# Quantised graph convolution, eight-head graph attention and a dense output network

A Trainium2 kernel in Tile, and a series of changes to it. Each change is traced through the code, then its result is given.

The kernel takes 26 row tiles of 128 nodes through a quantised linear layer, an adjacency product with normalisation, eight-head graph attention and a dense network. For each row tile `heads` computes the per-head features, splits them into high and low parts and stores them to DRAM; the last two row tiles also write their own rows straight into `f_even` and `dw`. In the attention stage each of the thirty-two attends runs 26 steps: the vector engine writes a `sel` tile (four slots), up to seven matmuls add it into `accs`, and the generator `all_edges` interleaves mask products into the single `mps` slot. The scalar engine expands masks into `mf` tiles and empties the PSUM sums. Slot releases and tracked dependencies give the data order, and `queue_behind` and `tc.issue_after` add scheduling edges where the stages overlap.

## The inputs

The reference program's inputs, by name, type and shape:

~~~text
x: float32 [3327, 1024]
adj: float32 [3327, 3327]
L0_gnn_adj_scaling_factor: float32 []
L0_gnn_weight: float32 [1024, 1024]
L0_gnn_wgt_alpha: float32 []
L0_gnn_act_alpha: float32 []
L0_gnn_act_alpha2: float32 []
L1_gnn_W: float32 [8, 1024, 64]
L1_gnn_a1: float32 [8, 64]
L1_gnn_a2: float32 [8, 64]
L1_gnn_W1: float32 [256, 512]
L1_gnn_b1: float32 [256]
L1_gnn_W2: float32 [256, 256]
L1_gnn_b2: float32 [256]
L1_gnn_W3: float32 [512, 256]
L1_gnn_b3: float32 [512]
L1_gnn_W4: float32 [1024, 512]
L1_gnn_b4: float32 [1024]
~~~

## The kernel

This version passes the check below. Parts that the changes do not touch are left out, as marked.

~~~python
from contextlib import ExitStack, nullcontext
import concourse.bass as bass
import concourse.tile as tile
from concourse import mybir
from concourse._compat import with_exitstack
from concourse.masks import make_identity
F32 = mybir.dt.float32
BF16 = mybir.dt.bfloat16
F32R = mybir.dt.float32r
U8 = mybir.dt.uint8
U16 = mybir.dt.uint16
I8 = mybir.dt.int8
AF = mybir.ActivationFunctionType
ALU = mybir.AluOpType
AX = mybir.AxisListType
PSUM = bass.MemoryType.PSUM
DRAM = bass.MemoryType.DRAM
P = 128
N = 3327
T = (N + P - 1) // P
NP = T * P
TH = T // 2
F = 1024
KF = F // P
FC = F // 512
NH = 8
HD = 64
EMB = NH * HD
HC = HD + 1
HW = 4 * HC
NPAIR = NH // 2
D1, D2, D3 = 256, 256, 512
EPS = 1e-5
SLOPE = 0.2
ROUND = 12582912.0
QA = 15.0
QW = 7.0
SUBS = [range(0, 7), range(7, 13), range(13, 20), range(20, 26)]
PARTS = SUBS
BATCHES = {12: 0, T - 3: 13}
GT = 2
def rows_of(t):
    return min(P, N - t * P)
def row_pieces(t):
    n = rows_of(t)
    m = n - n % 16
    return [r for r in (slice(0, m), slice(m, n)) if r.stop > r.start]
# ... lines 48 to 71 left out
):
    nc = tc.nc
    const = ctx.enter_context(tc.tile_pool(name="const", bufs=1))
    dram = ctx.enter_context(tc.tile_pool(name="dram", bufs=1, space=DRAM))
    small = ctx.enter_context(tc.tile_pool(name="small", bufs=4))
    ident = const.tile([P, P], F32, name="ident")
    make_identity(nc, ident)
    ident_b = const.tile([P, P], BF16, name="ident_b")
    nc.vector.tensor_copy(ident_b, ident)
    x1_d = dram.tile([NP, F], F32, name="x1_d")
    mask_d = dram.tile([T, P, T, P], U8, name="mask_d")
    feat_d = dram.tile([T, NH, P, HW], F32, name="feat_d")
    dsum_d = dram.tile([T, NPAIR, P, HW], F32, name="dsum_d")
    src_d = [dram.tile([NH, len(sub) * P], F32, name=f"src_d{i}") for i, sub in enumerate(SUBS)]
    enc_d = dram.tile([2, NP, EMB], U16, name="enc_d")
    const.tile([P, 112], F32, name="gap")
    ndst = const.tile([P, T, NH], F32, name="ndst")
    srcs = const.tile([P, T, NH], F32, name="srcs")
    ratio = const.tile([P, T, NH], F32, name="ratio")
    def reciprocal(t, name):
        r = const.tile([P, 1], F32, name=name)
        tc.keep_in_program_order(nc.vector.reciprocal(r, t))
        return r
    def scaled(t, c, name):
        r = const.tile([P, 1], F32, name=name)
        nc.gpsimd.tensor_scalar(r, t, c, None, ALU.mult)
        return r
    def load_rows(dst, ap, t):
        if rows_of(t) < P:
            nc.gpsimd.memset(dst, 0.0)
        for r in row_pieces(t):
            nc.sync.dma_start(dst[r], ap[t * P + r.start : t * P + r.stop, :])
    def half_inverse(v, tag, pin=lambda ins: ins):
        s, r, q = (small.tile([P, 1], F32, tag=tag + c, name=tag + c) for c in "srq")
        pin(nc.scalar.activation(s, v, AF.Sqrt))
        pin(nc.vector.reciprocal(r, s))
        pin(nc.vector.scalar_tensor_tensor(q, v, r, s, ALU.mult, ALU.add))
        pin(nc.vector.reciprocal(r, q))
        return r
    def normalised(dst, src):
        stats = small.tile([P, FC, 6], F32, tag="stats", name="stats")
        for c in range(FC):
            nc.vector.bn_stats(stats[:, c, :], src[:, c * 512 : (c + 1) * 512])
        mv = small.tile([P, 2], F32, tag="mv", name="mv")
        nc.vector.bn_aggr(mv, stats.rearrange("p c s -> p (c s)"))
        ins = nc.vector.tensor_scalar(dst, src, mv[:, 0:1], 0.0, ALU.subtract, ALU.max)
        v = small.tile([P, 1], F32, tag="lnv", name="lnv")
        nc.vector.tensor_scalar(v, mv[:, 1:2], EPS, None, ALU.add)
        return ins, v
    def queue_behind(ins, other):
        tc.add_manual_dep(
            ins.ins,
            other.ins.name,
            mybir.DependencyInfo(mybir.DependencyClass.NoSync, mybir.DependencyReason.DATA),
            reason="queue_behind",
        )
    def halves_of_words(words):
        return words.bitcast(U16).rearrange("p (n two) -> p two n", two=2)
    def large(stack, name, shape, dtype=F32):
        pool = tc.tile_pool(name=name, bufs=1, side="right", reuse_waits="tile")
        return stack.enter_context(pool).tile(shape, dtype, name=name)
    with tc.tile_pool(name="at", bufs=2, reuse_waits="tile") as atp:
        turned = None
        def adjacency(t, js, mk, turned):
            nj = len(js)
            r = slice(js[0], js[0] + nj)
            at = atp.tile([P, 7, P], F32, tag="at", name="at", bufs=3)[:, :nj]
            if mk is None:
                mk = atp.tile([P, T, P], U8, tag="mk", name="mk")
# ... lines 141 to 144 left out
            hi = atp.tile([P, 7, P], F32R, tag="hi", name="hi")[:, :nj]
# ... lines 146 to 148 left out
            lo = atp.tile([P, 7, P], F32R, tag="lo", name="lo")[:, :nj]
# ... lines 150 to 158 left out
        def adjacencies():
            for t in range(T):
                mk = None
                for js in PARTS:
                    hi, lo, mk = adjacency(t, js, mk, turned)
                    yield hi, lo
# ... lines 165 to 167 left out
        with tc.tile_pool(name="s1", bufs=2, reuse_waits="tile") as s1, tc.tile_pool(
            name="s1_mm", bufs=3, space=PSUM, reuse_waits="tile"
        ) as mm_ps, tc.tile_pool(name="s1_tp", bufs=2, space=PSUM, reuse_waits="tile") as tp_ps:
            ones = s1.tile([P, P], F32, name="ones", bufs=1)
            nc.gpsimd.memset(ones, 1.0)
            nth = s1.tile([P, P], F32, name="nth", bufs=1)
            nc.gpsimd.memset(nth, 1.0 / P)
            w_int = s1.tile([P, KF, F], BF16, name="w_int", bufs=1)
            w_stats = s1.tile([P, 2 + 4 * (KF - 2), 3], F32, name="w_stats", bufs=1)
            def pin(ins):
                tc.keep_in_program_order(ins)
            def small_ps(name):
                return mm_ps.tile([P, F], F32, tag="mm", name=name)
            row = const.tile([1, 4], F32, name="row")
# ... lines 182 to 184 left out
            def load(t0):
                xs = s1.tile([P, GT, F], F32, name="xs", bufs=3)
                for q in range(GT):
                    rows[t0 + q] = xs[:, q]
                return lambda q: load_rows(xs[:, q], x, t0 + q)
            def load_pair(t0):
                part = load(t0)
                for q in range(GT):
                    part(q)
            rows, stats, mvs, xbs, xqs, xqts, tps, mms = ({} for _ in range(8))
            def half_stats(t, c):
                if c == 0:
                    stats[t] = s1.tile([P, FC, 6], F32, name="stats1", bufs=4)
                pin(nc.vector.bn_stats(stats[t][:, c, :], rows[t][:, c * 512 : (c + 1) * 512]))
            def aggregate(t):
                if t // GT not in mvs:
                    mvs[t // GT] = s1.tile([P, GT, 2], F32, name="mv", bufs=3)
                d = mvs[t // GT][:, t % GT]
                pin(nc.vector.bn_aggr(d, stats.pop(t).rearrange("p c s -> p (c s)")))
            def measure(t):
                for c in range(FC):
                    half_stats(t, c)
                aggregate(t)
            def measure_on_scalar(mean, squares, src, name):
                junk = s1.tile([P, F], BF16, tag="xq", name="junk", bufs=3)
                total, nmean = (s1.tile([P, 1], F32, name=name + c, bufs=1) for c in "tm")
# ... lines 211 to 214 left out
                junk = s1.tile([P, F], BF16, tag="xq", name="junk", bufs=3)
                pin(nc.scalar.activation(junk, src, AF.Square, bias=nmean, accum_out=squares))
                yield
            def normaliser(p, engine=nc.gpsimd):
                v, s, r, q, nb = (
                    small.tile([P, GT], F32, tag=f"l0{c}", name=f"l0{c}") for c in "vsrqb"
                )
                mv = mvs.pop(p)
                def own(ins):
                    if engine is nc.vector:
                        pin(ins)
# ... lines 226 to 242 left out
            def to_bytes(t):
                rs, nb = ready.pop(t)
                xbs[t] = s1.tile([P, F], U8, name="xb")
                pin(nc.scalar.activation(xbs[t], rows.pop(t), AF.Relu, bias=nb, scale=rs))
            def by_tensor(t):
                return t % 3 == 0 or t in (1, 2, 4)
            def quantise(t, engine=nc.vector):
                xq = xqs[t] = s1.tile([P, F], BF16, name="xq", bufs=3)
                pin(engine.tensor_scalar(xq, xbs.pop(t), QA, None, ALU.min))
                xqts[t] = s1.tile([P, KF, P], BF16, name="xqt", bufs=4)
                if not by_tensor(t):
                    nc.sync.dma_start_transpose(xqts[t], xqs.pop(t))
            def transpose(t):
                tps[t] = tp_ps.tile([P, KF, P], BF16, name="tp")
                xq = xqs.pop(t)
                for k in range(KF):
                    pin(nc.tensor.transpose(tps[t][:, k, :], xq[:, k * P : (k + 1) * P], ident_b))
            def transposed(t):
                pin(nc.scalar.copy(xqts[t], tps.pop(t)))
            def product(t, c, k):
                if c == 0 and k == 0:
                    mms[t] = mm_ps.tile([P, F], F32, tag="mm", name="mm")
# ... lines 265 to 270 left out
                if c == FC - 1 and k == KF - 1:
                    del xqts[t]
            def products(t, c):
                for k in range(KF):
                    product(t, c, k)
            sbs = {}
            def support_bytes(t):
                sbs[t] = s1.tile([P, F], U8, tag="sb", name="sb", bufs=3)
                pin(nc.scalar.activation(sbs[t], mms.pop(t), AF.Relu, scale=to_s))
            def support(t, engine=nc.vector):
                pin(engine.tensor_scalar(s_int[t], sbs.pop(t), QA, None, ALU.min))
# ... lines 282 to 289 left out
            BY_ACT = (0, 3)
# ... lines 291 to 296 left out
            def weight_statistics(k):
                at = len(BY_ACT) + 4 * (k - sum(k > b for b in BY_ACT))
                for c in range(FC):
                    d = w_stats[:, at + 2 * c : at + 2 * c + 2].rearrange("p n s -> p (n s)")
                    pin(nc.vector.bn_stats(d, w[:, k, c * 512 : (c + 1) * 512]))
            def scale_and_bias(r, mean, factor, tag):
                b = small.tile([P, 1], F32, name=tag + "b", bufs=1)
                pin(nc.vector.tensor_scalar(r, r, factor, None, ALU.mult))
                pin(nc.vector.scalar_tensor_tensor(b, mean, -1.0, r, ALU.mult, ALU.mult))
                return r, b
            measure(0)
            mv0 = mvs[0][:, 0]
            every = const.tile([P, 4], F32, name="every")
# ... lines 310 to 314 left out
            to_q = const.tile([P, 1], F32, name="to_q")
# ... lines 316 to 331 left out
            to_s = const.tile([P, 1], F32, name="to_s")
# ... lines 333 to 340 left out
            w_mv = small.tile([P, 2], F32, name="w_mv")
# ... lines 342 to 345 left out
            dev = small.tile([P, 1], F32, name="w_dev")
# ... lines 347 to 350 left out
            mean = small.tile([P, 1], F32, name="w_mean")
            pin(nc.vector.tensor_copy(mean, ps[:, 0:1]))
            half_stats(1, 1)
            mvs[0] = s1.tile([P, GT, 2], F32, name="mv", bufs=3)
            aggregate(1)
            unbiased = F * F / (F * F - 1.0)
            sw, rw, qw, var = (small.tile([P, 1], F32, name=f"w{c}", bufs=1) for c in "srqv")
            pin(nc.scalar.activation(sw, ps2[:, 0:1], AF.Sqrt, scale=unbiased))
            pin(nc.vector.tensor_scalar(var, ps2[:, 0:1], unbiased, None, ALU.mult))
            v1, s1_, r1, q1 = (small.tile([P, 1], F32, name=f"x1{c}", bufs=1) for c in "vsrq")
# ... lines 361 to 368 left out
            def round_weight(c, k, engine=nc.scalar):
                r = slice(c * 512, (c + 1) * 512)
                wb = wbs[c, k] = s1.tile([P, 512], I8, name="wb", bufs=8)
                if engine is nc.vector:
                    pin(nc.vector.tensor_scalar(wb, w[:, k, r], mean, w_rs, ALU.subtract, ALU.mult))
                else:
                    pin(nc.scalar.activation(wb, w[:, k, r], AF.Identity, bias=w_nb, scale=w_rs))
            def clamp_weight(c, k, engine=nc.gpsimd):
                r = slice(c * 512, (c + 1) * 512)
                pin(engine.tensor_scalar(w_int[:, k, r], wbs.pop((c, k)), QW, -QW, ALU.min, ALU.max))
            def first(i):
                if i == 0:
                    pin(nc.vector.reciprocal(r1, s1_))
                elif i == 1:
                    pin(nc.vector.scalar_tensor_tensor(q1, v1, r1, s1_, ALU.mult, ALU.add))
                elif i == 2:
                    pin(nc.vector.reciprocal(r1, q1))
                else:
                    ready[1] = scale_and_bias(r1, mv1[:, 0:1], to_q, "x1")
            norms = {}
            def norm(p):
                if p not in norms:
                    norms[p] = normaliser(p, nc.vector)
                next(norms[p])
            def bytes_of(t):
                to_bytes(t)
                if t % 2:
                    load_pair(t + 5)
            ORDER = """
# ... lines 398 to 427 left out
            V = nc.vector
# ... lines 429 to 485 left out
        with tc.tile_pool(name="wh", bufs=1, reuse_waits="tile") as whp, tc.tile_pool(
            name="s2", bufs=2, reuse_waits="tile"
        ) as s2, tc.tile_pool(name="mm", bufs=2, space=PSUM, reuse_waits="tile") as mm_ps, tc.tile_pool(
            name="s2_wh", bufs=2, space=PSUM, reuse_waits="tile"
        ) as wh_ps, tc.tile_pool(name="s2_sp", bufs=1, space=PSUM, reuse_waits="tile") as sp_ps, tc.tile_pool(
            name="s2_last", bufs=1, space=PSUM, reuse_waits="tile"
        ) as last_ps:
            whead = whp.tile([P, KF, EMB], F32, name="whead")
            a1_t = whp.tile([P, EMB], F32, name="a1_t")
            a2_t = whp.tile([P, EMB], F32, name="a2_t")
            def transposed_by_dma(y):
                ht = s2.tile([P, KF, P], F32, name="ht", bufs=1)
                parts = []
                for c in range(FC):
                    yh = s2.tile([P, 2, 512], U16, name="yh", bufs=2)
                    nc.scalar.copy(yh, halves_of_words(y[:, c * 512 : (c + 1) * 512]))
                    yht = s2.tile([P, KF, P], U16, name="yht", bufs=2)
# ... lines 503 to 512 left out
            def transposed_by_tensor(y):
                ht = s2.tile([P, KF, P], F32, name="ht", bufs=1)
                ends, copies = [], []
                for g in range(KF // 4):
                    tp = last_ps.tile([P, 4, P], F32, tag="last", name="tp2")
                    turns = [
                        nc.tensor.transpose(tp[:, q, :], y[:, (4 * g + q) * P : (4 * g + q + 1) * P], ident)
                        for q in range(4)
                    ]
                    ends.append((turns[0], turns[-1]))
                    copies.append(nc.scalar.copy(ht[:, 4 * g : 4 * g + 4, :], tp))
                return ht, ends, copies
            def heads(t, ht, r, own=None):
                if t == T - 1:
                    whm = last_ps.tile([P, EMB], F32, tag="last", name="whm")
                else:
                    whm = wh_ps.tile([P, EMB], F32, name="whm")
                of_k, products, own_lows, own_ups = [], [], [], []
                for k in range(KF):
                    ins = nc.tensor.matmul(
                        whm, ht[:, k, :], whead[:, k, :], start=(k == 0), stop=(k == KF - 1)
                    )
                    of_k.append(ins)
                    if k == 0 and t < T - 1:
                        tc.keep_in_program_order(ins)
                wht = s2.tile([P, EMB], F32, name="wht", bufs=1)
                ins = taken = nc.scalar.activation(wht, whm, AF.Copy, scale=r)
                if t < T - 2:
                    tc.keep_in_program_order(ins)
                src = srcs[:, t]
                dst = small.tile([P, NH], F32, name="dst")
                for a_t, e in ((a1_t, src), (a2_t, dst)):
                    prod = s2.tile([P, EMB], F32, name="prod", bufs=1)
                    products.append(nc.vector.tensor_tensor(prod, wht, a_t, ALU.mult))
                    nc.vector.tensor_reduce(
                        e, prod.rearrange("p (h d) -> p h d", d=HD), AX.X, ALU.add
                    )
                nc.vector.tensor_scalar(ndst[:, t], dst, -1.0, None, ALU.mult)
                powers = [nc.scalar.activation(ratio[:, t], src, AF.Exp, scale=1.0 - SLOPE)]
                if t in BATCHES:
                    sp = sp_ps.tile([P, EMB], F32, name="sp")
                    first = BATCHES[t]
                    n = (t + 1 - first) * NH
                    nc.tensor.transpose(
                        sp[:n, :P], srcs[:, first : t + 1].rearrange("p t h -> p (t h)"), ident
                    )
                    srct = s2.tile([P, P], F32, name="srct")
                    nc.scalar.copy(srct[:n], sp[:n, :P])
                    for u in range(first, t + 1):
                        d, sub = next((d, sub) for d, sub in zip(src_d, SUBS) if u in sub)
# ... lines 563 to 566 left out
                ft = s2.tile([P, NH, 2, HC], F32, name="ft", bufs=1)
                wh3 = wht.rearrange("p (h d) -> p h d", d=HD)
                for q, slope in enumerate((1.0, SLOPE)):
                    powers.append(nc.scalar.activation(ft[:, :, q, HD], dst, AF.Exp, scale=slope))
                    scaled = nc.vector.tensor_tensor(
                        ft[:, :, q, :HD], wh3, ft[:, :, q, HD:].to_broadcast([P, NH, HD]), ALU.mult
                    )
                fw = s2.tile([P, NH, 2, 2 * HC], F32R, name="fw", bufs=1)
                f2 = ft.rearrange("p h q c -> p h (q c)")
                if own is not None:
                    parts = [dst[:, t].rearrange("p (q c) -> p q c", q=2) for dst in own]
                    ups = parts[0][:, 0], parts[1][:, 0].rearrange("p (e c) -> p e c", e=2)
                    downs = parts[0][:, 1], parts[1][:, 1].rearrange("p (e c) -> p e c", e=2)
                    values = f2[:, 0], ft[:, :2, 1]
                    for up, value in zip(ups, values):
                        own_ups.append(nc.scalar.copy(up, value))
                    for up, down, value in zip(ups, downs, values):
                        own_lows.append(nc.vector.tensor_tensor(down, value, up.bitcast(F32), ALU.subtract))
                highs = nc.scalar.copy(fw[:, :, 0], f2)
                lows = nc.vector.tensor_tensor(fw[:, :, 1], f2, fw[:, :, 0].bitcast(F32), ALU.subtract)
                dw = s2.tile([P, NPAIR, 2, 2, HC], F32R, name="dw", bufs=1)
                for q in range(2):
                    nc.scalar.copy(
                        dw[:, :, q],
                        fw[:, :, q, HC:].bitcast(F32).rearrange("p (g e) c -> p g e c", e=2),
                    )
                nc.gpsimd.dma_start(
# ... lines 594 to 596 left out
                nc.gpsimd.dma_start(
                    dsum_d[t].rearrange("g p c -> p g c"),
                    dw.bitcast(F32).rearrange("p g q e c -> p g (q e c)"),
                )
                return of_k, products, lows, powers, scaled, own_lows, own_ups, highs, taken
            before = None
            for t in range(T):
                xt = s2.tile([P, F], F32, name="xt2")
                with tc.issue_after(turned.ins) if turned is not None else nullcontext():
                    load_rows(xt, x, t)
                mm = mm_ps.tile([P, F], F32, tag="mm", name="mm2")
                for js in PARTS:
                    hi, lo = part
                    part = next(columns, None)
                    if js is PARTS[-1] and before is not None and t < T - 1:
                        heads(*before)
                    for q, j in enumerate(js):
                        for which in (hi, lo):
                            for c in range(FC):
                                nc.tensor.matmul(
                                    mm[:, c * 512 : (c + 1) * 512],
                                    which[:, q, :],
                                    s_int[j][:, c * 512 : (c + 1) * 512],
                                    start=(j == 0 and which is hi),
                                    stop=(j == T - 1 and which is lo),
                                )
                if t == 0:
# ... lines 624 to 629 left out
                y = s2.tile([P, F], F32, name="y", bufs=1)
# ... lines 631 to 639 left out
                ht, turned = transposed_by_dma(y)
                before = t, ht, r
            supp.close()
            wide = ctx.enter_context(ExitStack())
            xs = large(wide, "xs", [P, 7, 2, 2 * HC])
            masks = [None, large(wide, "mask1", [P, 6, T, P], U8)]
            early = ExitStack()
            dw = large(early, "dw", [P, T, HW], F32R)
            f_even = large(early, "f_even", [P, T, HW], F32R)
            masks[0] = large(early, "mask0", [P, 7, T, P], U8)
            kept = large(early, "kept", [P, 2, 2 * HC])
            of_k, products, lows, powers, scaled, own_lows, _, _, taken = heads(*before, own=(f_even, dw))
            queue_behind(products[0], lacking)
            queue_behind(taken, lacking)
            ht, turns, copies = transposed_by_tensor(y)
            queue_behind(turns[0][0], of_k[-1])
            queue_behind(copies[0], taken)
            queue_behind(powers[0], copies[-1])
            last = heads(T - 1, ht, r, own=(f_even, dw))
            queue_behind(last[1][0], lows)
    halves = [(SUBS[0], SUBS[1]), (SUBS[2], SUBS[3])]
    units = [(c, g) for c in range(2) for g in range(NPAIR)]
    attends = [(c, g, e, si) for c, g in units for e in range(2) for si in range(2)]
    STEPS = 4 * T
    EDGE = 13 * T
    FIRST = 7
    START = T - 2
    YOUNG = 9
    FRONT = 6
    LATE = 62
    LAST = 14
    with tc.tile_pool(name="srow0", bufs=1, reuse_waits="tile") as srow0, tc.tile_pool(
        name="sel", bufs=4, reuse_waits="tile"
    ) as selp, tc.tile_pool(name="mf0", bufs=1, reuse_waits="tile") as mf0, tc.tile_pool(
        name="mf1", bufs=1, reuse_waits="tile"
    ) as mf1, tc.tile_pool(name="srow1", bufs=1, reuse_waits="tile") as srow1, tc.tile_pool(
        name="md", bufs=2, reuse_waits="tile"
    ) as mdp, tc.tile_pool(name="f1", bufs=1, reuse_waits="tile") as f1p, tc.tile_pool(
        name="s3", bufs=1, reuse_waits="tile"
    ) as s3, tc.tile_pool(
        name="s3_acc", bufs=7, space=PSUM, reuse_waits="tile"
    ) as acc_ps, tc.tile_pool(name="s3_m", bufs=1, space=PSUM, reuse_waits="tile") as m_ps:
        f_odd = f1p.tile([P, T, HW], F32R, name="f_odd")
        def load_features(dst, ap, h, pieces):
            for js in pieces:
                r = slice(js[0], js[-1] + 1)
                nc.sync.dma_start(dst[:, r].bitcast(F32), ap[r, h].rearrange("t p c -> p t c"))
        def load_mask(si, sub, js=slice(0, T)):
            for b, t in enumerate(sub):
                ins = nc.sync.dma_start(masks[si][:, b, js], mask_d[t][:, js])
            return ins
        def load_src(i):
            c, g, e, si = attends[i]
            nb = len(halves[c][si])
            srow = (srow1 if i % 2 else srow0).tile([P, 7, P], F32, tag="srow", name="srow")
            ins = nc.sync.dma_start(
                srow[:, :nb].rearrange("p b i -> p (b i)"),
                src_d[2 * c + si][2 * g + e].partition_broadcast(P),
            )
            return srow, ins
        def last_src():
            first = max(BATCHES) + 1
            n = (T - first) * NH
            sp = m_ps.tile([P, 512], F32, tag="mps", name="sp2")
            nc.tensor.transpose(sp[:n, :P], srcs[:, first:].rearrange("p t h -> p (t h)"), ident)
            srct = s3.tile([P, P], F32, name="srct2")
            nc.scalar.copy(srct[:n], sp[:n, :P])
            for u in range(first, T):
                at = u - SUBS[-1][0]
# ... lines 709 to 711 left out
        def all_edges():
            for u, (c, g) in enumerate(units):
                blocks = [t for sub in halves[c] for t in sub]
                resident = u == 0 or units[u - 1][0] == c
                md = mdp.tile([P, 13, 2 * HC], F32, tag="md", name="md")
                mds.append(md)
                def mask_of(i):
                    if resident:
                        return masks[0][:, i] if i < 7 else masks[1][:, i - 7]
                    mask = s3.tile([P, T, P], U8, tag="mask1", name="mask1", bufs=2)
                    nc.sync.dma_start(mask, mask_d[blocks[i]])
                    return mask
                upcoming = mask_of(0)
                for i in range(len(blocks)):
                    mask = upcoming
                    if i + 1 < len(blocks):
                        upcoming = mask_of(i + 1)
                    ps = m_ps.tile([P, 512], F32, tag="mps", name="mps")[:, :HW]
                    for j in range(T):
                        if j % TH == 0:
                            mf = (mf1 if j else mf0).tile([P, TH, P], F32R, tag="mf", name="mf")
                            amid = u == i == 0
                            behind = nullcontext()
                            if u == 0 and i * T + j <= T:
                                behind = tc.issue_after((last[6] if i else powers)[-1].ins)
                            with behind:
                                ins = nc.scalar.copy(mf, mask[:, j : j + TH, :])
                            if amid:
                                queue_behind(last[-1], ins)
                            elif (u, i, j) == (0, 1, TH):
                                queue_behind(last[7], ins)
                        with tc.issue_after(added[0].ins) if (u, i, j) == (0, 1, 0) else nullcontext():
                            summed[:] = [
                                nc.tensor.matmul(
                                    ps, mf[:, j % TH, :], dw[:, j, :], start=(j == 0), stop=(j == T - 1)
                                )
                            ]
                        if j == T - 1:
                            if i in (0, 7):
                                part = mdp.tile([P, 7, 2, 2 * HC], F32, tag="part", name="part", bufs=1)
                            whole = ps.rearrange("p (q c) -> p q c", q=2)
                            if u == i == 0:
                                emptied.append(nc.scalar.copy(kept, whole))
                                queue_behind(last[7], emptied[0])
                            else:
                                if (u, i) == (0, 1):
                                    nc.scalar.copy(part[:, 0], kept)
                                nc.scalar.copy(part[:, i % 7], whole)
                            if i in (6, 12):
                                r = slice(i - i % 7, i + 1)
                                n = i % 7 + 1
                                nc.vector.tensor_tensor(md[:, r], part[:, :n, 0], part[:, :n, 1], ALU.add)
                        yield
                    if (u, i) == (0, 4):
                        last_src()
        def edge_steps(n):
            if n < YOUNG:
                return min(max(0, n - FIRST) * START, START)
            if n < LATE:
                return START + (EDGE - START) * (n - YOUNG) // (LATE - YOUNG)
            u = min((n - LATE) // STEPS, len(units) - 2)
            m = n - LATE - STEPS * u
            span = STEPS + (LAST if u == len(units) - 2 else 0)
            first = min(T, max(0, (m - 6) * 2))
            rest = (EDGE - T) * max(0, m - 19) // (span - 19)
            return EDGE * (u + 1) + first + min(rest, EDGE - T)
        mds, added, summed, emptied = [], [], [], []
        edges = all_edges()
        done = 0
        def close(i):
            c, g, e, si = attends[i]
            h = 2 * g + e
            sub = halves[c][si]
            nb = len(sub)
            md = mds[i // 4][:, sub[0] - 13 * c : sub[0] - 13 * c + nb, e * HC : (e + 1) * HC]
            sums = EDGE * (i // 4) + (EDGE if si else 7 * T)
            yield 0
            su = s3.tile([P, 7, 2, HC], F32, tag="su", name="su")
            s2d = su.rearrange("p b q c -> p b (q c)")
            pin(nc.vector.tensor_tensor(s2d[:, :nb], xs[:, :nb, 0], xs[:, :nb, 1], ALU.add))
            up, dn = su[:, :nb, 0], su[:, :nb, 1]
            for b, t in enumerate(sub):
                nc.scalar.activation(up[:, b], up[:, b], AF.Copy, scale=ratio[:, t, h : h + 1])
            yield sums
            pin(nc.vector.tensor_tensor(dn, md, dn, ALU.subtract))
            yield 0
            pin(nc.vector.tensor_tensor(up, up, dn, ALU.add))
            yield 0
            rs = small.tile([P, 7, 1], F32, tag="rs", name="rs")
            pin(nc.vector.reciprocal(rs[:, :nb], up[:, :, HD:]))
            ht = s3.tile([P, 7, HD], F32, tag="ht3", name="ht3", bufs=2)
            for b in range(nb):
                nc.scalar.activation(ht[:, b], up[:, b, :HD], AF.Copy, scale=rs[:, b])
            ex = s3.tile([P, 7, HD], F32, tag="ex", name="ex")
            nc.scalar.activation(ex[:, :nb], ht[:, :nb], AF.Relu, scale=-1.0)
            nc.scalar.activation(ex[:, :nb], ex[:, :nb], AF.Exp, scale=-1.0)
            yield 0
            pin(
                nc.vector.scalar_tensor_tensor(
                    ht[:, :nb], ex[:, :nb], -1.0, ht[:, :nb], ALU.add, ALU.max
                )
            )
            eh = s3.tile([P, 7, HD], F32, tag="ex", name="eh").rearrange("p b d -> p (b d)")
            eh = eh.bitcast(U16).rearrange("p (q n) -> p q n", q=2)[:, :, : nb * HD]
            nc.scalar.copy(eh, halves_of_words(ht[:, :nb].rearrange("p b d -> p (b d)")))
            for q in range(2):
                nc.gpsimd.dma_start(
                    enc_d[q, sub[0] * P : (sub[-1] + 1) * P, h * HD : (h + 1) * HD].rearrange(
                        "(b p) d -> p b d", p=P
                    ),
                    eh[:, q].rearrange("p (b d) -> p b d", d=HD),
                )
        def pin(ins):
            tc.keep_in_program_order(ins)
        closing = []
        def close_more():
            if closing and closing[0][1] <= done:
                gen = closing[0][0]
                need = next(gen, None)
                closing[0] = gen, need
                if need is None:
                    closing.pop(0)
        old, young = PARTS[:3], [range(20, 24)]
        ins = load_mask(0, SUBS[0], slice(0, TH))
        with tc.issue_after(ins.ins):
            srow, ins = load_src(0)
        queue_behind(turned, ins)
        with tc.issue_after(turned.ins):
            load_features(f_even, feat_d, 0, old[:1])
            ins = load_mask(0, SUBS[0], slice(TH, T))
        with tc.issue_after(ins.ins):
            load_features(f_even, feat_d, 0, old[1:])
            load_features(dw, dsum_d, 0, old)
            load_features(dw, dsum_d, 0, young)
            load_features(f_even, feat_d, 0, young)
            load_mask(1, SUBS[1])
            load_features(f_odd, feat_d, 1, old + young + [range(T - 2, T - 1), range(T - 1, T)])
        for i, (c, g, e, si) in enumerate(attends):
            if i == len(attends) - 1:
                early.close()
                mlp = ctx.enter_context(ExitStack())
                def nodes(name):
                    n = large(mlp, name, [P, T * HW])
                    return (
                        n[:, : 4 * EMB].bitcast(U16).rearrange("p (q r) -> p q r", q=2),
                        n[:, 4 * EMB : 4 * (EMB + F)].rearrange("p (q e) -> p q e", q=4),
                    )
# ... lines 859 to 868 left out
                def weight(ap, k, m):
                    at = next(w_at)
                    wt = weights[:, at : at + k * m].rearrange("p (k m) -> p k m", k=k)
                    nc.sync.dma_start(wt, ap.rearrange("(k p) m -> p k m", p=P))
                    return wt
                def by_feature(enc, cols):
                    k = EMB // P
                    return enc[:, :, : k * cols].rearrange("p q (k c) -> p q k c", k=k)
                def load_encoded(i, tiles):
                    rows = slice(tiles[0] * P, (tiles[-1] + 1) * P)
                    for q in range(2):
                        nc.sync.dma_start_transpose(
                            by_feature(enc_x1[i][0], rows.stop - rows.start)[:, q], enc_d[q, rows]
                        )
                def load_x1(i, tiles):
                    for q, t in enumerate(tiles):
                        nc.sync.dma_start(enc_x1[i][1][:, q, :], x1_d[t * P : (t + 1) * P, :])
                load_encoded(0, range(0, 4))
                load_x1(0, range(0, 4))
                w1 = weight(w1t, EMB // P, D1)
                with nc.allow_non_contiguous_dma(reason="biases of a few hundred elements"):
                    for bb, ap in ((bb1, b1), (bb2, b2), (bb3, b3)):
                        m = ap.shape[0] // P
# ... lines 892 to 895 left out
                def first_layer():
                    for k in range(EMB // P):
                        with tc.issue_after(freed.ins) if k > 1 else nullcontext():
                            nc.scalar.copy(
                                halves_of_words(enct0[:, k]), by_feature(enc_x1[0][0], 512)[:, :, k]
                            )
                        yield
                    for m in range(D1 // P):
                        ps = m_ps.tile([P, 512], F32, tag="mps", name="h0_ps")
                        for k in range(EMB // P):
                            nc.tensor.matmul(
                                ps,
                                w1[:, k, m * P : (m + 1) * P],
                                enct0[:, k],
# ... lines 910 to 912 left out
                            if k == EMB // P - 1:
                                nc.scalar.activation(
                                    h1_0[:, m], ps, AF.Relu, bias=bb1[:, m : m + 1]
                                )
                            yield
# ... lines 918 to 920 left out
            nb = len(sub)
            f = f_odd if e else f_even
            srow_next = load_src(i + 1)[0] if i + 1 < len(attends) else None
            accs = [acc_ps.tile([P, HW], F32, tag="acc", name="acc") for _ in sub]
            for j in range(T):
                n = i * T + j
                k, m = divmod(n - 20, 2 * T)
                if m == 0 and 1 <= k < 2 * len(units) - 1:
                    ck, gk = units[(k + 1) // 2]
                    load_features(f_even if k % 2 else f_odd, feat_d, 2 * gk + (k + 1) % 2, [range(T)])
                u, m = divmod(n - LATE, STEPS)
                if m == 0 and 0 <= u < len(units) - 1:
                    load_features(dw, dsum_d, units[u + 1][1], PARTS)
                if n in (STEPS * NPAIR - T, STEPS * NPAIR):
                    si1 = (n - (STEPS * NPAIR - T)) // T
                    load_mask(si1, halves[1][si1])
                sel = selp.tile([P, 7, P], F32R, tag="sel", name="sel")
                behind = nullcontext()
                if i == 0 and j >= 4:
                    behind = tc.issue_after((scaled if j < 8 else last[4]).ins)
                with behind:
                    ins = nc.vector.scalar_tensor_tensor(
                        sel[:, :nb],
# ... lines 944 to 948 left out
                    )
                if i == 0 and j < 4:
                    queue_behind(resumed, ins)
                elif i == 0 and j == 7:
                    for later in (*own_lows, lows):
                        queue_behind(later, ins)
                elif i == 0 and j == 9:
                    for later in last[5]:
                        queue_behind(later, ins)
                elif i == 0 and j == 14:
                    queue_behind(last[2], ins)
                behind = nullcontext()
                if i == 0 and j < 18:
                    behind = tc.issue_after(
                        (turns[0][1], *[turns[1][1]] * 3, *[last[0][-1]] * 4, *summed * 10)[j].ins
                    )
                with behind:
                    for b in range(nb):
                        ins = nc.tensor.matmul(
                            accs[b], sel[:, b, :], f[:, j, :], start=(j == 0), stop=(j == T - 1)
                        )
                added[:] = [ins]
                if i == 0 and j in (0, 3):
                    queue_behind(turns[1][0] if j == 0 else last[0][0], ins)
                while done < edge_steps(n + 1):
                    next(edges)
                    done += 1
                    if done % T == 0:
                        break
                if i == len(attends) - 1 and FRONT <= j and (j < FRONT + 4 or j % 2 == 0):
                    next(first_group, None)
                pace = 2 if len(closing) > 1 else 3
                if j % pace == pace - 1:
                    close_more()
            srow = srow_next
            for b in range(nb):
                freed = nc.scalar.copy(xs[:, b], accs[b].rearrange("p (q c) -> p q c", q=2))
            gen = close(i)
            closing.append((gen, next(gen)))
        while closing:
            close_more()
    with tc.tile_pool(name="s4", bufs=2, reuse_waits="tile") as s4, tc.tile_pool(
        name="s4_ps", bufs=4, space=PSUM, reuse_waits="tile"
    ) as ps_p, tc.tile_pool(name="s4_o", bufs=2, space=PSUM, reuse_waits="tile") as o_ps:
        enc_x1.append(nodes("nodes1"))
        groups = [range(t0, min(t0 + 4, T)) for t0 in range(0, T, 4)]
        def dense(xt, wt, bt, cols, tag, by_input=False):
            k_n, m_n = wt.shape[1], wt.shape[2] // P
            yt = s4.tile([P, m_n, 512], F32, tag=tag, name=tag)
            order = [(k, m) for m in range(m_n) for k in range(k_n)]
            pss = {}
            for k, m in sorted(order) if by_input else order:
                if k == 0:
                    pss[m] = ps_p.tile([P, 512], F32, tag="ps", name=f"{tag}_ps")
                ins = nc.tensor.matmul(
                    pss[m][:, :cols],
                    wt[:, k, m * P : (m + 1) * P],
# ... lines 1006 to 1011 left out
                if k == k_n - 1:
                    nc.scalar.activation(
                        yt[:, m, :cols], pss[m][:, :cols], AF.Relu, bias=bt[:, m : m + 1]
                    )
            return yt
        def joined(g):
            load_encoded(g % 2, groups[g])
            xt = s4.tile([P, EMB // P, 512], F32, name="enct")
            n = len(groups[g]) * P
            for k in range(EMB // P):
                nc.scalar.copy(halves_of_words(xt[:, k, :n]), by_feature(enc_x1[g % 2][0], n)[:, :, k])
            return xt
        def rows_out(t, x1, h3, q, halfway=lambda: None):
            nc.vector.tensor_tensor(x1[:, q, :], x1[:, q, :], bb4, ALU.add)
            yo = s4.tile([P, F], F32, name="yo")
            def leave(c, sums):
                nc.vector.tensor_tensor(yo[:, c], sums, x1[:, q, c], ALU.add)
                for queue, r in zip((nc.sync, nc.scalar), row_pieces(t)):
                    queue.dma_start(out[t * P + r.start : t * P + r.stop, c], yo[r, c])
            by_halves = t == T - 1
            whole = None if by_halves else o_ps.tile([P, F], F32, name="o")
            for c in range(FC):
                cs = slice(c * 512, (c + 1) * 512)
                ps = ps_p.tile([P, 512], F32, tag="ps", name="o_half") if by_halves else whole[:, cs]
                for k in range(D3 // P):
                    nc.tensor.matmul(
                        ps,
                        h3[:, k, q * P : (q + 1) * P],
                        w4[:, k, cs],
# ... lines 1041 to 1062 left out
                def next_layer():
                    nonlocal h
                    if following[q] is not None:
                        wt, bt, tag = following[q]
                        h = dense(h, wt, bt, len(groups[g + 1]) * P, tag)
# ... lines 1068 to 1072 left out
def kernel(**inputs):
# ... lines 1074 to 1101 left out
    for name, v in given.items():
        v = np.ascontiguousarray(v)
        arrays[f"in_{name}"] = v
        args.append(
            nc.dram_tensor(f"in_{name}", v.shape, mybir.dt.from_np(v.dtype), kind="ExternalInput").ap()
        )
    args.append(nc.dram_tensor("out_0", (N, F), F32, kind="ExternalOutput").ap())
# ... lines 1109 to 1112 left out
~~~

## The check

Each version is built for the chip and then run in the instruction-level simulator with its race detector on. The run must end, and the outputs must be finite and agree with the reference within bounds. A version can fail by a data race (a PSUM bank conflict among them), a semaphore race, a deadlock, NaN or inf, wrong values, a read of memory that it has not written, or a refusal by the build. The simulator fills memory that was never written with NaN and refuses most reads of bytes that still belong to an earlier tile. Tile gives a tile its slot at its first write; tiles of one tag take their slots in the order in which the code first writes them, while other ready work may be reordered; a deadlock over slots is found when the kernel is built.

## Change 1, to the kernel above

~~~diff
--- before.py
+++ after.py
@@ -955,7 +955,7 @@
                 elif i == 0 and j == 9:
                     for later in last[5]:
                         queue_behind(later, ins)
-                elif i == 0 and j == 14:
+                elif i == 0 and j == 11:
                     queue_behind(last[2], ins)
                 behind = nullcontext()
                 if i == 0 and j < 18:
~~~

The change queues `last[2]`, the final `lows` subtraction, behind the `sel` instruction of step 11 of the first attend instead of step 14. Two things are to be checked: whether the `sel` write at `j == 11` can get its slot without waiting on `last[2]`, and whether `last[2]` still runs after `last[7]` has written the half of `fw` that it reads.

The `sel` pool has `bufs=4`, so the write at `j == 11` takes the slot that step 7 used. That slot is freed by the seven matmuls of step 7, which are issued behind entry 7 of the tuple, `last[0][-1]`, the closing matmul into `whm`. The `sel` write itself is issued behind `last[4]`, the `scaled` product that fills `ft`. Both precede `lows` inside `heads`. `queue_behind(last[2], ins)` makes `lows` wait for the `sel`, never the reverse, so the slot comes free without it.

`lows` subtracts `fw[:, :, 0].bitcast(F32)`, and `last[7]` is `highs`, the copy that writes that half of `fw`. This read-after-write is tracked on the tile, whichever step the manual edge names. `last[7]` waits for `emptied[0]` and the `mf` copy at `(0, 1, TH)`. Those need the first block's 26 matmuls, the `mf1` slot and `kept`, which is opened while `s2` is open and so lies on none of its bytes. None of them waits for `lows`: the kernel above passes with `lows` held behind step 14, and `sel` tiles are first written in code order, so the edge to step 11 asks for less. `lows` runs after `highs` and no circle forms.

Verdict: it passes the check.

Result: the version passed the check.

## Change 2, to the kernel above

This one passes the check and is taken as given; a later change starts from it.

~~~diff
--- before.py
+++ after.py
@@ -749,14 +749,7 @@
                         if j == T - 1:
                             if i in (0, 7):
                                 part = mdp.tile([P, 7, 2, 2 * HC], F32, tag="part", name="part", bufs=1)
-                            whole = ps.rearrange("p (q c) -> p q c", q=2)
-                            if u == i == 0:
-                                emptied.append(nc.scalar.copy(kept, whole))
-                                queue_behind(last[7], emptied[0])
-                            else:
-                                if (u, i) == (0, 1):
-                                    nc.scalar.copy(part[:, 0], kept)
-                                nc.scalar.copy(part[:, i % 7], whole)
+                            emptied = nc.scalar.copy(part[:, i % 7], ps.rearrange("p (q c) -> p q c", q=2))
                             if i in (6, 12):
                                 r = slice(i - i % 7, i + 1)
                                 n = i % 7 + 1
~~~

## Change 3, on top of change 2

This one passes the check and is taken as given; a later change starts from it.

~~~diff
--- before.py
+++ after.py
@@ -647,7 +647,6 @@
             dw = large(early, "dw", [P, T, HW], F32R)
             f_even = large(early, "f_even", [P, T, HW], F32R)
             masks[0] = large(early, "mask0", [P, 7, T, P], U8)
-            kept = large(early, "kept", [P, 2, 2 * HC])
             of_k, products, lows, powers, scaled, own_lows, _, _, taken = heads(*before, own=(f_even, dw))
             queue_behind(products[0], lacking)
             queue_behind(taken, lacking)
~~~

## Change 4, on top of change 3

~~~diff
--- before.py
+++ after.py
@@ -598,7 +598,7 @@
                     dsum_d[t].rearrange("g p c -> p g c"),
                     dw.bitcast(F32).rearrange("p g q e c -> p g (q e c)"),
                 )
-                return of_k, products, lows, powers, scaled, own_lows, own_ups, highs, taken
+                return of_k, products, lows, powers, scaled, own_lows, own_ups, taken
             before = None
             for t in range(T):
                 xt = s2.tile([P, F], F32, name="xt2")
@@ -647,7 +647,7 @@
             dw = large(early, "dw", [P, T, HW], F32R)
             f_even = large(early, "f_even", [P, T, HW], F32R)
             masks[0] = large(early, "mask0", [P, 7, T, P], U8)
-            of_k, products, lows, powers, scaled, own_lows, _, _, taken = heads(*before, own=(f_even, dw))
+            of_k, products, lows, powers, scaled, own_lows, _, taken = heads(*before, own=(f_even, dw))
             queue_behind(products[0], lacking)
             queue_behind(taken, lacking)
             ht, turns, copies = transposed_by_tensor(y)
@@ -733,6 +733,8 @@
                             behind = nullcontext()
                             if u == 0 and i * T + j <= T:
                                 behind = tc.issue_after((last[6] if i else powers)[-1].ins)
+                            elif (u, i) == (0, 1):
+                                behind = tc.issue_after(emptied.ins)
                             with behind:
                                 ins = nc.scalar.copy(mf, mask[:, j : j + TH, :])
                             if amid:
@@ -947,7 +949,7 @@
                 elif i == 0 and j == 9:
                     for later in last[5]:
                         queue_behind(later, ins)
-                elif i == 0 and j == 14:
+                elif i == 0 and j == 11:
                     queue_behind(last[2], ins)
                 behind = nullcontext()
                 if i == 0 and j < 18:
~~~

The change drops `highs` from the tuple `heads` returns, orders the `mf` copy at `(0, 1, TH)` behind `emptied`, and queues `last[2]` behind the `sel` of step 11 instead of 14. Two things are to be checked: whether `part` can take its slot before that `mf` copy is needed, and whether `last[7]` names an instruction on which the `mf` copy at `(0, 1, TH)` does not depend.

`heads` now returns eight values: index 6 is still `own_ups`, and index 7 is `taken`, the line `nc.scalar.activation(wht, whm, AF.Copy, scale=r)`. The `mf` copy at `(0, 1, TH)` is issued behind `emptied`, which reads `ps` after the first block's 26 matmuls. The one at `j == 25` reads `dw[:, 25]`, which the last `heads` fills through `own=(f_even, dw)` from `ft`, and `ft` is computed from `wht`. Whatever lies under `part`, `emptied` already needs `taken`.

The unchanged `queue_behind(last[7], ins)` now puts `taken` behind that same `mf` copy. The circle is `taken`, `wht`, `ft`, `dw[:, 25]`, the 26th matmul, `emptied`, the `mf` copy, `taken`. The one `mf1` slot closes it too: the tile of `(0, 0, TH)` is held until that 26th matmul.

From step 8 on, `sel` is issued behind `last[4]`, which also reads `wht`. Attend 0 halts there, its `srow` keeps the single slot of `srow0`, and `load_src(2)` waits for that slot for ever.

Verdict: it deadlocks.

Result: the version deadlocked.

~~~text
DeadlockException: Deadlock detected!
Tile srow_7333 (needed by I-7334, InstDMACopy from kernel.py::694) is waiting for a slot of tag 'srow' (without tag= or offset=, a tile's tag is its name) of pool 'srow0' (bufs=1); all of that tag's slots are held by srow_6899.
If the tiles on a line above must be live at the same time, raise bufs= for their tag or give some of them another tag.
  line 1103, in kernel: with tile.TileContext(nc) as tc:
~~~

## Change 5, to the kernel above

~~~diff
--- before.py
+++ after.py
@@ -738,14 +738,11 @@
                                 ins = nc.scalar.copy(mf, mask[:, j : j + TH, :])
                             if amid:
                                 queue_behind(last[-1], ins)
-                            elif (u, i, j) == (0, 1, TH):
+                            elif (u, i, j) == (0, 1, 0):
                                 queue_behind(last[7], ins)
-                        with tc.issue_after(added[0].ins) if (u, i, j) == (0, 1, 0) else nullcontext():
-                            summed[:] = [
-                                nc.tensor.matmul(
-                                    ps, mf[:, j % TH, :], dw[:, j, :], start=(j == 0), stop=(j == T - 1)
-                                )
-                            ]
+                        summed[:] = [
+                            nc.tensor.matmul(ps, mf[:, j % TH, :], dw[:, j, :], start=(j == 0), stop=(j == T - 1))
+                        ]
                         if j == T - 1:
                             if i in (0, 7):
                                 part = mdp.tile([P, 7, 2, 2 * HC], F32, tag="part", name="part", bufs=1)
~~~

The change queues `last[7]` behind the `mf` copy at `(0, 1, 0)` instead of `(0, 1, TH)`, and issues the matmul at `(0, 1, 0)` without ordering it behind `added[0]`. Two things are to be checked: whether that matmul writes the single `mps` slot only after `emptied[0]` has read it, and whether the `mf` copy at `(0, 1, 0)` can run without waiting on `last[7]`.

`m_ps` has one slot for tag `mps`, and each block asks for a new `ps`. The second block's tile gets the slot at its first write, the matmul at `(0, 1, 0)`, once the first block's tile is released by its 26 matmuls and by `emptied[0]`, which copies `whole` into `kept`. The slot therefore orders that write. `added[0]` is an attend matmul of step 10 into `accs[6]`, a tile of `acc_ps`; the removed edge carried no data.

The `mf` copy at `(0, 1, 0)` has `i * T + j` equal to 26, so it is issued behind `last[6][-1]`, a copy out of `ft` that needs nothing from `highs`. It takes the one `mf0` slot, freed by first-block matmuls 0 to 12. `last[7]` waits for this copy and for `emptied[0]`, and neither waits for it: the first block reads `dw[:, 25]` from `own_ups` and `own_lows`, and `kept` is opened while `s2` is open, so it lies on none of its bytes. No circle forms.

Verdict: it passes the check.

Result: the version passed the check.
